# A change to a kernel

A Trainium2 kernel in Tile for eight cores. Each change is traced through the code before it is run; then its result is given, and at the end why.

## The inputs

From the reference program:

~~~python
kernel_name = 'mk_xattn_seq_d1_seqx_r4_e59146'
~~~

The reference program's inputs, by name, type and shape, before any split over the cores:

~~~text
x: bfloat16 [8, 512, 256]
ctx_1024: bfloat16 [8, 1601, 256]
L0_xattn_Wq: bfloat16 [256, 256]
L0_xattn_bq: bfloat16 [256]
L0_xattn_Wk: bfloat16 [256, 256]
L0_xattn_bk: bfloat16 [256]
L0_xattn_Wv: bfloat16 [256, 256]
L0_xattn_bv: bfloat16 [256]
L0_xattn_Wo: bfloat16 [256, 256]
L0_xattn_bo: bfloat16 [256]
L0_xattn_ln_g: bfloat16 [256]
L0_xattn_ln_b: bfloat16 [256]
~~~

## The kernel

This version passes the check below.

~~~python
from concourse import mybir
from concourse.libnrt import PhysicalAddress, logical_to_physical_core_id
from concourse.masks import make_identity
from concourse.kernels.custom_comms.operand import get_peer_info
BF = mybir.dt.bfloat16
F32 = mybir.dt.float32
U32 = mybir.dt.uint32
ALU = mybir.AluOpType
ACTF = mybir.ActivationFunctionType
ET = mybir.EngineType
N = 512
D = 256
S = 1601
KT = 13
TAIL = S - 12 * 128
SPLITS = [(0, 2), (2, 1), (3, 1)]
def input_shard_spec():
    b = ("core_a", "core_b", "hbm")
    return {"x": (b, None, None), "ctx_1024": (b, None, None)}
def kernel(tc, ins, outs):
    nc = tc.nc
    out = outs[0]
    x, ctx = ins["x"], ins["ctx_1024"]
    W = {k: ins["L0_xattn_" + k] for k in ("Wq", "bq", "Wk", "bk", "Wv", "bv", "Wo", "bo", "ln_g", "ln_b")}
    with (
        tc.sbuf_pool(name="const", bufs=1) as cp,
        tc.sbuf_pool(name="ptile", bufs=24) as pp,
        tc.sbuf_pool(name="work", bufs=3) as wp,
        tc.psum_pool(name="ps", bufs=3) as sps,
        tc.psum_pool(name="pa", bufs=1) as aps,
        tc.psum_pool(name="pm", bufs=1) as mps,
    ):
        every = cp.tile([128, 8, 4, D], BF, name="every")
        with tc.collective(replica_groups=[list(range(8))], shared_outs=[every[:]], sems=len(SPLITS)) as cc:
            body(tc, nc, cc, out, x, ctx, W, every, cp, pp, wp, sps, aps, mps)
def body(tc, nc, cc, out, x, ctx, W, every, cp, pp, wp, sps, aps, mps):
    x_sb = cp.tile([128, 4, D], BF, name="x_sb")
    c_sb = cp.tile([128, KT, D], BF, name="c_sb")
    wq_sb = cp.tile([128, 2, D], BF, name="wq_sb")
    wk_sb = cp.tile([128, 2, D], BF, name="wk_sb")
    wv_sb = cp.tile([128, 2, D], BF, name="wv_sb")
    brow = cp.tile([1, 2, 16, 32], BF, name="brow")
    bv_b = cp.tile([128, D], BF, name="bv_b")
    g_b = cp.tile([128, D], BF, name="g_b")
    b_b = cp.tile([128, D], BF, name="b_b")
    wo_p = cp.tile([128, 4, D], BF, name="wo_p")
    xs = x[0].rearrange("(p t) d -> p t d", t=4)
    cmain = ctx[0][0:1536, :].rearrange("(p t) d -> p t d", t=12)
    zb = cp.tile([128, 512], BF, name="zb")
    nc.vector.memset(brow[:, 0].rearrange("p h d -> p (h d)").bitcast(U32), 0)
    nc.vector.memset(brow[:, 1].rearrange("p h d -> p (h d)").bitcast(U32), 0x3F803F80)
    nc.vector.memset(zb[:, 0:256].bitcast(U32), 0)
    nc.gpsimd.dma_start(out=brow[:, 0, :, 0:16], in_=W["bq"][:].rearrange("(o h d) -> o h d", o=1, d=16))
    nc.gpsimd.dma_start(out=brow[:, 1, :, 0:16], in_=W["bk"][:].rearrange("(o h d) -> o h d", o=1, d=16))
    nc.sync.dma_start(out=x_sb[:, 0:2], in_=xs[:, 0:2])
    nc.scalar.dma_start(out=wq_sb[:], in_=W["Wq"][:, :].rearrange("(k p) n -> p k n", p=128))
    nc.sync.dma_start(out=c_sb[:, 0:2], in_=cmain[:, 0:2])
    nc.scalar.dma_start(out=wk_sb[:], in_=W["Wk"][:, :].rearrange("(k p) n -> p k n", p=128))
    nc.sync.dma_start(out=c_sb[:, 2:4], in_=cmain[:, 2:4])
    nc.sync.dma_start(out=c_sb[:, 4:8], in_=cmain[:, 4:8])
    nc.sync.dma_start(out=c_sb[:, 8:12], in_=cmain[:, 8:12])
    nc.sync.dma_start(out=c_sb[0:TAIL, 12], in_=ctx[0][1536:S, :])
    nc.sync.dma_start(out=x_sb[:, 2:4], in_=xs[:, 2:4])
    nc.sync.dma_start(out=wv_sb[:], in_=W["Wv"][:, :].rearrange("(k p) n -> p k n", p=128))
    nc.sync.dma_start(out=bv_b[:], in_=W["bv"][:].partition_broadcast(128))
    ident = cp.tile([128, 128], BF, name="ident")
    make_identity(nc, ident[:])
    wqp = cp.tile([128, 2, 16, 32], BF, name="wqp")
    wkp = cp.tile([128, 2, 16, 32], BF, name="wkp")
    warm = cp.tile([128, 8], F32, name="warm")
    nc.vector.memset(warm[:], 0.0)
    nc.scalar.activation(warm[:], warm[:], ACTF.Exp)
    nc.vector.memset(wqp[:].rearrange("p k h d -> p (k h d)").bitcast(U32), 0)
    nc.vector.memset(wkp[:].rearrange("p k h d -> p (k h d)").bitcast(U32), 0)
    v_p = cp.tile([128, KT, 16, 32], BF, name="v_p")
    nc.vector.memset(zb[:, 256:512].bitcast(U32), 0)
    for t in range(0, 12, 4):
        nc.gpsimd.memset(v_p[:, t:t + 4, :, 16:32], 1.0)
    nc.gpsimd.memset(v_p[:, 12, :, 16:32], 1.0)
    nc.gpsimd.memset(wo_p[:], 0.0)
    mhalf = cp.tile([128, 4], F32, name="mhalf")
    nc.gpsimd.memset(mhalf[:], -0.5)
    wsrc = W["Wo"][:, :].rearrange("(g j d) n -> j d g n", j=4, d=16)
    for j in range(4):
        nc.sync.dma_start(out=wo_p[32 * j:32 * j + 16], in_=wsrc[j])
    nc.sync.dma_start(out=wo_p[16:17, 0, :], in_=W["bo"][:].unsqueeze(0))
    nc.sync.dma_start(out=g_b[:], in_=W["ln_g"][:].partition_broadcast(128))
    nc.sync.dma_start(out=b_b[:], in_=W["ln_b"][:].partition_broadcast(128))
    def wpad(dst, src, h0, h1):
        nc.vector.tensor_copy(dst[:, :, h0:h1, 0:16], src[:].rearrange("p k (h d) -> p k h d", d=16)[:, :, h0:h1])
    xT = cp.tile([128, 2, 4, 128], BF, name="xT")
    QT = cp.tile([128, 4, 512], BF, name="QT")
    KTt = cp.tile([128, 4, KT * 128], BF, name="KTt")
    cT = cp.tile([128, 2, KT, 128], BF, name="cT")
    bias_f = cp.tile([128, 2, 4], F32, name="bias_f")
    def bank(shape, dt=F32, early=False):
        if early == "acc":
            flat = acc_t[:].rearrange("p a b -> p (a b)")
            if dt == BF:
                flat = flat.bitcast(BF)
            n = 1
            for d in shape[1:]:
                n *= d
            flat = flat[:, 0:n]
            if len(shape) == 2:
                return flat
            if len(shape) == 3:
                return flat.rearrange("p (a b) -> p a b", a=shape[1])
            return flat.rearrange("p (a b c) -> p a b c", a=shape[1], b=shape[2])
        if early:
            return sps.tile(shape, dt, name="s", tag="s", padded_shape=None)
        return mps.tile(shape, dt, name="m", tag="m")
    def bias_cols():
        ps = bank([128, 2, 4])
        for i in range(2):
            for g in range(4):
                nc.tensor.matmul(ps[:, i, g:g + 1], lhsT=brow[0:1, i, 4 * g:4 * g + 4, :], rhs=ident[0:1, 0:1], start=True, stop=True)
        nc.vector.tensor_copy(bias_f[:], ps[:])
    def x_transpose(t0, nt, early=False):
        ps = bank([128, 2, nt, 128], BF, early)
        for k in range(2):
            for t in range(nt):
                nc.tensor.transpose(ps[:, k, t, :], x_sb[:, t0 + t, 128 * k:128 * k + 128], ident[:])
        nc.vector.tensor_copy(xT[:, :, t0:t0 + nt], ps[:])
    def q_proj(g, t0, nt, early=False):
        ps = bank([128, nt * 128], F32, early)
        for k in range(2):
            nc.tensor.matmul(ps[:], lhsT=wqp[:, k, 4 * g:4 * g + 4, :], rhs=xT[:, k, t0:t0 + nt], start=(k == 0), stop=(k == 1))
        nc.vector.tensor_scalar(QT[:, g, t0 * 128:(t0 + nt) * 128], ps[:], bias_f[:, 0, g:g + 1], 0.25, op0=ALU.add, op1=ALU.mult)
    def c_transpose(t0, nt, early=False, eng="dve"):
        ps = bank([128, 2, nt, 128], BF, early)
        for k in range(2):
            for t in range(nt):
                rows = TAIL if t0 + t == 12 else 128
                nc.tensor.transpose(ps[:, k, t, 0:rows], c_sb[0:rows, t0 + t, 128 * k:128 * k + 128], ident[0:rows, 0:rows])
        w = TAIL if t0 == 12 else 128
        if eng == "act":
            nc.scalar.copy(cT[:, :, t0:t0 + nt, 0:w], ps[:, :, :, 0:w])
        else:
            nc.vector.tensor_copy(cT[:, :, t0:t0 + nt, 0:w], ps[:, :, :, 0:w])
    def k_proj(g, t0, nt, early=False, eng="dve"):
        cols = (nt - 1) * 128 + (TAIL if t0 + nt == KT else 128)
        ps = bank([128, cols], F32, early)
        for k in range(2):
            nc.tensor.matmul(ps[:], lhsT=wkp[:, k, 4 * g:4 * g + 4, :],
                             rhs=cT[:, k].rearrange("p t c -> p (t c)")[:, t0 * 128:t0 * 128 + cols], start=(k == 0), stop=(k == 1))
        dst = KTt[:, g, t0 * 128:t0 * 128 + cols]
        if eng == "act":
            nc.scalar.activation(dst, ps[:], ACTF.Identity, bias=bias_f[:, 1, g:g + 1])
        else:
            nc.vector.tensor_scalar(dst, ps[:], bias_f[:, 1, g:g + 1], None, op0=ALU.add)
    def v_proj(t0, nt, early=False):
        ps = bank([128, nt, D], F32, early)
        rows = TAIL if t0 == 12 else 128
        for t in range(nt):
            for k in range(2):
                nc.tensor.matmul(ps[0:rows, t], lhsT=cT[:, k, t0 + t, 0:rows], rhs=wv_sb[:, k], start=(k == 0), stop=(k == 1))
        for t in range(nt):
            nc.vector.tensor_tensor(v_p[0:rows, t0 + t, :, 0:16], ps[0:rows, t].rearrange("p (h d) -> p h d", d=16),
                                    bv_b[0:rows].rearrange("p (h d) -> p h d", d=16), op=ALU.add)
    def dummy(n, k=1):
        ps = mps.tile([128, 512], F32, name="m", tag="m")
        for _ in range(k):
            nc.tensor.matmul(ps[0:32, 0:n], lhsT=zb[:, 0:32], rhs=zb[:, 0:n], start=True, stop=True)
    def warm_pe(n, k):
        for _ in range(k):
            nc.tensor.matmul(acc_t[0:32].rearrange("p a b -> p (a b)")[:, 0:n], lhsT=zb[:, 0:32], rhs=zb[:, 0:n], start=True, stop=True)
    acc_t = aps.tile([128, 2, 256], F32, name="acc")
    sched = tc.manual_schedule(engines={ET.PE, ET.Activation})
    sched.__enter__()
    warm_pe(256, 14)
    wpad(wqp, wq_sb, 0, 4)
    wpad(wkp, wk_sb, 0, 4)
    x_transpose(0, 2, early=True)
    warm_pe(256, 2)
    c_transpose(0, 2, early=True)
    bias_cols()
    q_proj(0, 0, 2, early=True)
    warm_pe(256, 1)
    k_proj(0, 0, 2, early=True, eng="act")
    warm_pe(256, 1)
    c_transpose(2, 2)
    warm_pe(256, 1)
    def rest_pads():
        wpad(wqp, wq_sb, 4, 16)
        wpad(wkp, wk_sb, 4, 16)
    done = {("q", 0), ("k", 0, 0), ("k", 0, 1), ("k", 0, 2), ("k", 0, 3)}
    def T(f, *a):
        return (f, a)
    def run_task(t):
        f, a = t
        f(*a)
        if f is q_proj and a[1] == 0:
            done.add(("q", a[0]))
        if f is k_proj:
            for i in range(a[2]):
                done.add(("k", a[0], a[1] + i))
        if f is v_proj:
            for i in range(a[1]):
                done.add(("v", a[0] + i))
    A = "acc"
    plan = {
        0: [T(k_proj, 0, 2, 2), T(c_transpose, 4, 4, A)],
        1: [T(k_proj, 0, 4, 4), T(c_transpose, 8, 4, A)],
        2: [T(k_proj, 0, 8, 4), T(c_transpose, 12, 1, A)],
        3: [T(k_proj, 0, 12, 1), T(v_proj, 0, 2, A), T(x_transpose, 2, 2)],
        4: [T(v_proj, 2, 2, A), T(rest_pads), T(q_proj, 1, 0, 4)],
        5: [T(v_proj, 4, 2), T(k_proj, 1, 0, 4)],
        6: [T(v_proj, 6, 2), T(k_proj, 1, 4, 4)],
        7: [T(v_proj, 8, 2), T(k_proj, 1, 8, 4)],
        8: [T(v_proj, 10, 2), T(k_proj, 1, 12, 1)],
        9: [T(v_proj, 12, 1)],
        10: [T(q_proj, 2, 0, 4)], 12: [T(k_proj, 2, 0, 4)], 14: [T(k_proj, 2, 4, 4)], 16: [T(k_proj, 2, 8, 4)], 17: [T(k_proj, 2, 12, 1)],
        18: [T(q_proj, 3, 0, 4)], 19: [T(k_proj, 3, 0, 4)], 21: [T(k_proj, 3, 4, 4)], 23: [T(k_proj, 3, 8, 4)], 25: [T(k_proj, 3, 12, 1)],
        26: [T(q_proj, 0, 2, 2)],
    }
    FILL = 1024
    attnT = cp.tile([128, 4, 512], BF, name="attnT")
    def score(g, q0, w, kt0, nk, hp):
        rows = TAIL if kt0 == 12 else 128
        ps = sps.tile([128, 2, 512], F32, name="s", tag="s")
        p = pp.tile([128, 2, nk, w], BF, name=f"p{nk}", tag="p")
        for i in range(nk):
            for hh in range(2):
                j = 2 * hp + hh
                k0 = (kt0 + i) * 128
                nc.tensor.matmul(ps[0:rows, hh, i * w:(i + 1) * w], lhsT=KTt[32 * j:32 * j + 32, g, k0:k0 + rows],
                                 rhs=QT[32 * j:32 * j + 32, g, q0:q0 + w], start=True, stop=True, tile_position=(32 * j, 0))
        nc.scalar.activation(p[0:rows].rearrange("p h k w -> p h (k w)"), ps[0:rows, :, 0:nk * w], ACTF.Exp)
        return p
    nacc = [0]
    def av(g, acc, kt0, i, ptiles):
        rows = TAIL if kt0 == 12 else 128
        for j in range(4):
            nc.tensor.matmul(acc[32 * j:32 * j + 32], lhsT=v_p[0:rows, kt0 + i, 4 * g + j, :],
                             rhs=ptiles[j // 2][0:rows, j % 2, i], start=(kt0 + i == 0), stop=(kt0 + i == 12), tile_position=(0, 32 * j))
    def finish(g, acc, q0, w):
        den = wp.tile([128, 256], F32, name="den", tag="den")
        num = wp.tile([128, 256], F32, name="num", tag="num")
        nc.vector.stream_shuffle(den[:, 0:w], acc, [16] * 32)
        nc.vector.tensor_copy(num[:, 0:w], acc)
        rec = wp.tile([128, 256], F32, name="rec", tag="rec")
        nc.vector.reciprocal(rec[:, 0:w], den[:, 0:w])
        nc.vector.tensor_tensor(attnT[:, g, q0:q0 + w], num[:, 0:w], rec[:, 0:w], op=ALU.mult)
    def ep_head(s, t0, nt, last):
        o = mps.tile([128, 2, D], F32, name="m", tag="m")
        for t in range(nt):
            nc.tensor.matmul(o[:, t], lhsT=ident[:], rhs=x_sb[:, t0 + t], start=True, stop=False)
            for g in range(3 if last else 4):
                nc.tensor.matmul(o[:, t], lhsT=attnT[:, g, (t0 + t) * 128:(t0 + t + 1) * 128], rhs=wo_p[:, g], start=False, stop=(g == 3))
        return o
    def ep_tail(s, t0, nt, o, last):
        st = wp.tile([128, 2, 6], F32, name="st", tag="st")
        mv = wp.tile([128, 2, 2], F32, name="mv", tag="mv")
        rs = wp.tile([128, 2], F32, name="rs", tag="rs")
        ve = wp.tile([128, 2], F32, name="ve", tag="ve")
        for t in range(nt):
            if last:
                nc.tensor.matmul(o[:, t], lhsT=attnT[:, 3, (t0 + t) * 128:(t0 + t + 1) * 128], rhs=wo_p[:, 3], start=False, stop=True)
            nc.vector.bn_stats(st[:, t], o[:, t])
            nc.vector.bn_aggr(mv[:, t], st[:, t])
        nc.vector.tensor_scalar(ve[:, 0:nt], mv[:, 0:nt, 1], 1e-5, None, op0=ALU.add)
        nc.gpsimd.tensor_tensor(rs[:, 0:nt], ve[:, 0:nt], mhalf[:, 0:nt], op=ALU.pow)
        us = []
        for t in range(nt):
            u = wp.tile([128, D], F32, name="u", tag="u")
            nc.vector.scalar_tensor_tensor(u[:], o[:, t], mv[:, t, 0:1], g_b[:], op0=ALU.subtract, op1=ALU.mult)
            us.append(u)
        for t in range(nt):
            nc.vector.scalar_tensor_tensor(every[:, 0, t0 + t], us[t][:], rs[:, t:t + 1], b_b[:], op0=ALU.mult, op1=ALU.add)
    def epilogue(s, t0, nt):
        ep_tail(s, t0, nt, ep_head(s, t0, nt, False), False)
    orow = out[:, :, :].rearrange("b (p t) d -> p b t d", t=4)
    def ship(s, t0, nt):
        tl = slice(t0, t0 + nt)
        for arm in tc.SwitchCoreId([ET.Pool, ET.SP], n=128):
            rank = arm.logical % 8
            base = arm.logical - rank
            if rank:
                peer = get_peer_info(arm.pa, _pa(arm, base))
                cc.remote_dma(every[:, rank, tl], every[:, 0, tl], remote_sem=cc.sems[s], pid=peer.peer_pid,
                              routing_id=peer.peer_routing_id, dma_engine_mask=peer.peer_dma_mask)
            else:
                if s == 0:
                    cc.wait_entry_barrier(synchronizes=[every[:]])
                inc = 0
                for r in range(1, 8):
                    inc += get_peer_info(_pa(arm, base + r), arm.pa).peer_dma_mask.bit_count()
                cc.wait_inc(cc.sems[s], inc, acquire=[every[:]])
                for t in range(t0, t0 + nt):
                    nc.sync.dma_start(out=orow[:, :, t], in_=every[:, :, t])
    LAG = 2
    HALF = 950
    units = []
    for s, (t0, nt) in enumerate(SPLITS):
        w = nt * 128
        step = 512 // w
        for g in range(4):
            for kt0 in list(range(0, 12, step)) + [12]:
                units.append((s, t0 * 128, w, g, kt0, 1 if kt0 == 12 else step))
    pend = []
    accs = {}
    ships = []
    def pop_kt():
        (s, q0, w, g, kt0, nk), pt, i = pend[0]
        if kt0 + i == 0:
            accs[g] = acc_t[:, nacc[0] % 2, 0:w]
            nacc[0] += 1
        av(g, accs[g], kt0, i, pt)
        if kt0 == 12:
            finish(g, accs[g], q0, w)
            if g == 3 and s < len(SPLITS) - 1:
                ships.append([3, s])
        pend[0][2] += 1
        if i + 1 == nk:
            pend.pop(0)
        return w
    def cols(t):
        f, a = t
        if f is c_transpose or f is x_transpose:
            return 256 * a[1]
        if f is q_proj or f is k_proj:
            return 256 * a[2]
        if f is v_proj:
            return 512 * a[1]
        return 0
    hold = 0
    for n, u in enumerate(units):
        s, q0, w, g, kt0, nk = u
        assert ("q", g) in done and ("k", g, kt0 + nk - 1) in done, u
        pend.append([u, [score(g, q0, w, kt0, nk, hp) for hp in range(2)], 0])
        fill = FILL if s == 0 else 0
        for t in plan.get(n, []):
            fill -= cols(t)
            run_task(t)
        for e in ships:
            e[0] -= 1
        if ships and ships[0][0] <= 0:
            e = ships.pop(0)[1]
            epilogue(e, *SPLITS[e])
            ship(e, *SPLITS[e])
        if n > 9 and fill > 100:
            dummy(min(512, fill), max(1, fill // 512))
        if hold:
            hold -= 1
            continue
        for _ in range(2):
            if len(pend) > LAG and n >= 5:
                kt, nk = pend[0][0][4], pend[0][0][5]
                if all(("v", kt + k) in done for k in range(nk)):
                    for _ in range(nk):
                        pop_kt()
                    if kt == 12:
                        hold = 1
                        break
    last = len(SPLITS) - 1
    while pend[0][0][4] != 12:
        pop_kt()
    o = ep_head(last, *SPLITS[last], True)
    pop_kt()
    ep_tail(last, *SPLITS[last], o, True)
    sched.__exit__(None, None, None)
    ship(last, *SPLITS[last])
def _pa(arm, logical):
    return PhysicalAddress.from_phys(logical_to_physical_core_id(logical, arm.node_id_4), node_id=arm.node_id_4)
~~~

## The check

Each version is built for the chip and then run in the instruction-level simulator with its race detector on. The run must end, and the outputs must be finite and agree with the reference within bounds. A version can fail by a data race, a semaphore race, a deadlock, NaN or inf, wrong values, a read of memory that it has not written, or a refusal by the build. The simulator fills memory that was never written with NaN and refuses most reads of bytes that still belong to an earlier tile. Tile gives a tile its slot at its first write; tiles of one tag take their slots in the order in which the code first writes them, while other ready work may be reordered; a deadlock over slots is found when the kernel is built. The race detector takes semaphore waits and drains, with what follows from them, as order. Queue order serves between TensorE's matmuls and transposes, except in the row-tile case below; on another engine it does not order a compute instruction's write after an earlier compute instruction's read, whatever the distance. It also counts as data races, when nothing orders them, two engines on one PSUM bank and 32-partition quadrant, reads included; two matmuls from different row tiles of one tiling mode into one bank and quadrant; and two Pool instructions in which different Q7 cores both read or both write the same 16 partitions, the cores being counted from each operand's start partition. A wait on an engine's compute instruction covers its earlier compute instructions. Most reads of SBUF or PSUM bytes last written under another tensor's name are refused, padding included.

## Change 1, to the kernel above

~~~diff
--- before.py
+++ after.py
@@ -24,7 +24,7 @@
     W = {k: ins["L0_xattn_" + k] for k in ("Wq", "bq", "Wk", "bk", "Wv", "bv", "Wo", "bo", "ln_g", "ln_b")}
     with (
         tc.sbuf_pool(name="const", bufs=1) as cp,
-        tc.sbuf_pool(name="ptile", bufs=24) as pp,
+        tc.sbuf_pool(name="ptile", bufs=32) as pp,
         tc.sbuf_pool(name="work", bufs=3) as wp,
         tc.psum_pool(name="ps", bufs=3) as sps,
         tc.psum_pool(name="pa", bufs=1) as aps,
@@ -205,14 +205,11 @@
         2: [T(k_proj, 0, 8, 4), T(c_transpose, 12, 1, A)],
         3: [T(k_proj, 0, 12, 1), T(v_proj, 0, 2, A), T(x_transpose, 2, 2)],
         4: [T(v_proj, 2, 2, A), T(rest_pads), T(q_proj, 1, 0, 4)],
-        5: [T(v_proj, 4, 2), T(k_proj, 1, 0, 4)],
-        6: [T(v_proj, 6, 2), T(k_proj, 1, 4, 4)],
-        7: [T(v_proj, 8, 2), T(k_proj, 1, 8, 4)],
-        8: [T(v_proj, 10, 2), T(k_proj, 1, 12, 1)],
-        9: [T(v_proj, 12, 1)],
-        10: [T(q_proj, 2, 0, 4)], 12: [T(k_proj, 2, 0, 4)], 14: [T(k_proj, 2, 4, 4)], 16: [T(k_proj, 2, 8, 4)], 17: [T(k_proj, 2, 12, 1)],
-        18: [T(q_proj, 3, 0, 4)], 19: [T(k_proj, 3, 0, 4)], 21: [T(k_proj, 3, 4, 4)], 23: [T(k_proj, 3, 8, 4)], 25: [T(k_proj, 3, 12, 1)],
-        26: [T(q_proj, 0, 2, 2)],
+        5: [T(k_proj, 1, 0, 4)], 6: [T(v_proj, 4, 2)], 7: [T(k_proj, 1, 4, 4)], 8: [T(v_proj, 6, 2)],
+        9: [T(k_proj, 1, 8, 4)], 10: [T(v_proj, 8, 2)], 11: [T(v_proj, 10, 2), T(k_proj, 1, 12, 1)], 12: [T(q_proj, 2, 0, 4)],
+        13: [T(k_proj, 2, 0, 4)], 14: [T(v_proj, 12, 1)], 15: [T(k_proj, 2, 4, 4)], 17: [T(k_proj, 2, 8, 4)],
+        19: [T(k_proj, 2, 12, 1), T(q_proj, 3, 0, 4)], 20: [T(k_proj, 3, 0, 4)], 22: [T(k_proj, 3, 4, 4)], 24: [T(k_proj, 3, 8, 4)],
+        26: [T(k_proj, 3, 12, 1)], 27: [T(q_proj, 0, 2, 2)],
     }
     FILL = 1024
     attnT = cp.tile([128, 4, 512], BF, name="attnT")
@@ -329,9 +326,8 @@
         s, q0, w, g, kt0, nk = u
         assert ("q", g) in done and ("k", g, kt0 + nk - 1) in done, u
         pend.append([u, [score(g, q0, w, kt0, nk, hp) for hp in range(2)], 0])
-        fill = FILL if s == 0 else 0
+        work = sum(cols(t) for t in plan.get(n, []))
         for t in plan.get(n, []):
-            fill -= cols(t)
             run_task(t)
         for e in ships:
             e[0] -= 1
@@ -339,22 +335,28 @@
             e = ships.pop(0)[1]
             epilogue(e, *SPLITS[e])
             ship(e, *SPLITS[e])
-        if n > 9 and fill > 100:
-            dummy(min(512, fill), max(1, fill // 512))
+            work += 1024
+        pops = min(2, (1700 - work) // 512) if kt0 < 12 else 0
         if hold:
             hold -= 1
-            continue
-        for _ in range(2):
-            if len(pend) > LAG and n >= 5:
-                kt, nk = pend[0][0][4], pend[0][0][5]
-                if all(("v", kt + k) in done for k in range(nk)):
-                    for _ in range(nk):
-                        pop_kt()
-                    if kt == 12:
-                        hold = 1
-                        break
+            pops = 0
+        navs = 0
+        while pops > 0 and n >= 5 and len(pend) > LAG:
+            kt, nk = pend[0][0][4], pend[0][0][5]
+            if not all(("v", kt + k) in done for k in range(nk)):
+                break
+            for _ in range(nk):
+                pop_kt()
+            navs += 1
+            pops -= 1
+            if kt == 12:
+                hold = 1
+                break
+        fill = 1350 - work - 512 * navs
+        if s == 0 and n > 9 and fill >= 128:
+            dummy(min(512, fill), max(1, fill // 512))
     last = len(SPLITS) - 1
-    while pend[0][0][4] != 12:
+    while len(pend) > 1:
         pop_kt()
     o = ep_head(last, *SPLITS[last], True)
     pop_kt()
~~~

### Trace

1. The diff, in order.
- Hunk 1: pool `ptile` goes from 24 to 32 slots of tag `p`.
- Hunk 2: `plan` moves later `v_proj`, `k_proj` and `q_proj` calls to other units. It touches `m` tiles, `v_p`, `KTt` and `QT`.
- Hunk 3: `work` replaces the running `fill`.
- Hunk 4: a shipment adds 1024 to `work`, `pops` is computed from `work` and `kt0`, `hold` zeroes `pops`, and the dummies move after the pops.
- Hunk 4, tail: the drain loop becomes `while len(pend) > 1`.
- No semaphore, shape or DMA line changes.

2. Space. A `p` tile is `[128, 2, nk, w]` bf16 with nk*w at most 512, so 2 KiB per partition. The pool grows from 48 to 64 KiB. The const tiles come to roughly 85 KiB (`every` 16, `v_p` 13, `KTt` 13, `c_sb` and `cT` 6.5 each, the rest small), and work takes about 13 KiB. That is near 160 KiB, far from the roughly 208 KiB the Trainium skill's SBUF page gives as usable. PSUM is untouched: three 4 KiB score tiles, `acc` and `m`, 8 banks.

3. Units. For s=0, w=256 and step=2, so kt0 runs 0,2,..,10,12: 7 units per g, numbers 0 to 27. For s=1 and s=2, step=4 gives kt0 0,4,8,12: 4 units per g, numbers 28 to 43 and 44 to 59.

4. Does each score find its Q and K? The assert precedes the tasks of the same n.
- g=1 is units 7 to 13. `q_proj(1)` is at 4. K tiles 0-3 come at 5, 4-7 at 7 (needed at 9), 8-11 at 9 (needed at 11), 12 at 11 (needed at 13).
- g=2 is units 14 to 20. Q is at 12, K at 13, 15 (needed 16), 17 (needed 18), 19 (needed 20).
- g=3 is units 21 to 27. Q is at 19, K at 20, 22 (needed 23), 24 (needed 25), 26 (needed 27).
- `q_proj(0, 2, 2)` writes `QT[:, 0, 256:512]` at 27. The assert cannot see this one, because `done` holds ("q", 0) from the start. The first reader is unit 28, q0=256, one unit later, and `xT` 2:4 was filled at n=3. Every score follows its producer.

5. V tiles. Plan units 3, 4, 6, 8, 10, 11 and 14 fill tiles 0-1, 2-3, 4-5, 6-7, 8-9, 10-11 and 12. The pop loop keeps `if not all(("v", kt + k) in done ...): break`, so no av reads `v_p` early there. The tail loop has no such test, but by then every tile is done.

6. Could `pend` outgrow the slots? Each entry holds two `p` tiles, and PE order is fixed, so more than 16 entries at a score could deadlock. By hand, with `pops = min(2, (1700 - work) // 512)`:
- n=0..4: no pops, pend 5. n=5: work 1024, one pop (u0), 5. n=6: kt0=12, 6.
- n=7,8,9,10: work 1024, one pop each (u1 to u4), 6. At n=8 the head needs V 4-5, done at 6; at n=10 it needs 8-9, run just before.
- n=11: work 1280, 420//512=0, 7. n=12: pop u5, 7. n=13: 8.
- n=14: work 512, two allowed; u6 has kt=12, so finish, hold, break: 8. n=15: hold, 9. n=16: grows to 10, pops u7 and u8, 8.
- n=17: 8. n=18: 7. n=19: 8. n=20: 9. n=21: 10, pops u12 and u13, 8. n=22: 9. n=23: 10 then 8. n=24: 8. n=25: 7. n=26: work 256, pops u19 and u20, 6. n=27: 7.
- n=28,29,30: two pops each, 4. n=31: 5.
The peak is 10 entries, 20 tiles out of 32. Negative quotients simply skip the while. No slot cycle forms.

7. Do both early shipments happen? At n=32, u27 (s=0, g=3) pops, and `ships` gets [3, 0]. It counts down at 33, 34 and 35, and the epilogue and ship run at 35. From there the pattern per group is two pops, hold, two pops, none: u30-31 at 36, u34-35 at 40, u38-39 at 44, u42-43 at 48. At 48 the s=1 entry is appended, and it ships at 51. Then u46-47 go at 52, u50-51 at 56, u52-53 at 58. Both are issued inside the loop, in order 0, 1, then 2 at the end, so `wait_entry_barrier` and each `cc.sems[s]` keep their sequence and counts.

8. The tail. After n=59, `pend` is u54 to u59: g=2 kt0 8 and 12, then g=3 kt0 0, 4, 8, 12. The former condition would have stopped at u55, with g=2's finish ahead of it. `while len(pend) > 1` pops through u55, which runs `finish(2)`, then u56 to u58, leaving exactly u59. `ep_head` then reads `attnT` groups 0 to 2, all written. The final `pop_kt` finishes g=3 before `ep_tail` reads `attnT[:, 3]`. No earlier s=1 finish is left that could append a lost shipment.

9. Accumulators. The two `acc_t` halves share one 2 KiB bank. Does a new group's start flag damage an open group? The PSUM page says `first_mm` clears bits over the bank and quadrant, not data. Pops are strictly sequential, so the earlier group has had its last matmul; only its data is still read by `finish`. In the tail g=3 starts directly after `finish(2)` without a hold, and the two use different halves of one bank. Tile serialises PE against VectorE on that bank, so the missing gap costs time only. The `A` tasks remain at n=0..4, before the first av at n=5.

10. Dummies. Sizes: 1350 gives (512, 2) at 13 and 20; 326 gives (326, 1) at 14, 15, 16 and 21; 838 gives (512, 1) at 27; at 11, 70 is under 128. Each writes `ps[0:32, 0:n]` within one bank, reading `zb` columns below 512, all of which two memsets cover. The tile is `m` with one slot; its predecessors are other dummies, which nothing reads, or are read by VectorE evictions that depend on no later PE work. `s == 0` keeps dummies out of the span where `ep_head` holds `m` open. No cycle arises.

11. Races on row tiles. `score` is unchanged: its row tiles j go to separate banks by `hh`, and a reused score slot waits for its Exp. The av matmuls use column tiles in `acc`, and the moved projections go to `m`. Reordering these brings no two row tiles into one bank.

12. Weighing. No certain fault was met. The riskiest new access is `ep_head` reading `attnT` group 2 after the reworked drain; `while len(pend) > 1` with the tail u54 to u59 closes it, and the peak of 20 tiles in 32 slots closes the deadlock. The forecast is a pass, with a small remainder for scheduling interplay.

Verdict before the run: it passes the check (chance of passing: 92 in 100).

### Result

The version passed the check.

## Why change 1 passed

A near version read memory that it had not written, or went out of bounds:

~~~text
concourse.bass_interp.WorkerFailure: Worker process crashed during simulation: 3 (exit code 1), 5 (exit code 1), 8 (exit code 1)
Worker 3 raised RuntimeError: Attempt to read data for sbuf tensor attnT_236 (id: 29) accessed memory that's uninitialized
(The other workers' errors are in this exception's `raised`, and on stderr.)
~~~

From that version to this one:

~~~diff
--- before.py
+++ after.py
@@ -357,5 +357,5 @@
             dummy(min(512, fill), max(1, fill // 512))
     last = len(SPLITS) - 1
-    while pend[0][0][4] != 12:
+    while len(pend) > 1:
         pop_kt()
     o = ep_head(last, *SPLITS[last], True)
~~~

The easiest place to break was the final drain, because the reworked loop keeps a longer backlog. New lines such as `pops = min(2, (1700 - work) // 512) if kt0 < 12 else 0` pop nothing on a unit with kt0=12, and `hold` skips another. Recounted, u52 and u53 pop at n=58 and nothing pops at n=59, so `pend` holds u54 to u59: g=2 kt0 8 and 12, then all four units of g=3.

The near version's `while pend[0][0][4] != 12:` stops with u55 at the head, so `finish` for g=2 has not run. `ep_head(last, ..., True)` then reads `attnT[:, g, 384:512]` for g = 0 to 2, and the g=2 columns were not yet written. The message names that tensor: "sbuf tensor attnT_236 ... uninitialized". `while len(pend) > 1:` pops through u58 and leaves only u59, whose `pop_kt` finishes g=3 before `ep_tail` reads it.

The rule comes from the code (a group reaches `attnT` only through `finish` at kt0=12) and from the message. The earlier kernel carried the old condition safely: it popped on kt0=12 units too, down to `LAG = 2`, which leaves u58 and u59 at the end once its backlog is down to two.

On a chip. No chip run of this version is shown, and a pass in the simulator leaves that open.

The trace in hindsight. Step 8 decided it: it found u54 to u59 pending and saw that the former condition stops at u55, which is the near version's failure. Step 10 is false in "1350 gives (512, 2) at 13 and 20": both units run a four-tile `k_proj` (1024 columns), so fill is 326 and the dummy is (326, 1). Its list "326 gives (326, 1) at 14, 15, 16 and 21" is incomplete: 13, 18, 20, 22, 23 and 25 belong to it. Every size stays within `zb` and one bank, so its conclusion stands. The peak of 10 entries in step 6 recounts correctly. The pass settles the doubts about slots and shared `acc_t` halves for the simulator.

To carry over. When a change alters how fast a software backlog is drained, list by hand what is still pending after the last loop trip, and check that the closing loop's stop condition leaves exactly the entry the code after it expects.
